# A change to a kernel

A Trainium2 kernel in raw Bass. Each change is traced through the code before it is run; then its result is given, and at the end why.

## The inputs

From the reference program:

~~~python
kernel_name = 'mk_prb_d1_jaxref_r8_b21353'
_drawn_inputs = setup_inputs
def setup_inputs(seed: int=0):
    np.random.seed(seed)
    _w = jnp.asarray
    def _L0_attn_setup():
        import jax, jax.numpy as jnp
        import numpy as np
        import math
        N_EMBED = 256
        N_HEAD = 16
        HEAD_DIM = N_EMBED // N_HEAD // 2
        LAYER = 2
        LAMBDA_INIT = 0.8 - 0.6 * math.exp(-0.3 * (LAYER - 1))
        B, T = (2, 256)
        EPS = 1e-05
        def _causal_sdpa(q, k, v):
            Tq = q.shape[2]
            scale = 1.0 / math.sqrt(q.shape[-1])
            scores = jnp.einsum('bhqd,bhkd->bhqk', q, k) * scale
            mask = jnp.tril(jnp.ones((Tq, Tq), dtype=bool))
            scores = jnp.where(mask, scores, -jnp.inf)
            probs = jax.nn.softmax(scores, axis=-1)
            return jnp.einsum('bhqk,bhkv->bhqv', probs, v)
        key = jax.random.key(seed)
        ks = jax.random.split(key, 7)
        s = 1.0 / math.sqrt(N_EMBED)
        return {'x': jax.random.normal(ks[0], (B, T, N_EMBED), dtype=jnp.float32), 'Wqkv': jax.random.normal(ks[1], (N_EMBED, 3 * N_EMBED), dtype=jnp.float32) * s, 'Wproj': jax.random.normal(ks[2], (N_EMBED, N_EMBED), dtype=jnp.float32) * s, 'lambda_q1': jax.random.normal(ks[3], (HEAD_DIM,), dtype=jnp.float32) * 0.1, 'lambda_k1': jax.random.normal(ks[4], (HEAD_DIM,), dtype=jnp.float32) * 0.1, 'lambda_q2': jax.random.normal(ks[5], (HEAD_DIM,), dtype=jnp.float32) * 0.1, 'lambda_k2': jax.random.normal(ks[6], (HEAD_DIM,), dtype=jnp.float32) * 0.1}
    _L0_attn_in = _L0_attn_setup()
    def _L0_ffn_setup():
        import jax, jax.numpy as jnp
        import numpy as np
        BF16 = jnp.bfloat16
        E4M3 = jnp.float8_e4m3fn
        FEATURES = 256
        HIDDEN = 1024
        B, S = (4, 256)
        def _qdot(x, w, out_dtype=BF16):
            return jnp.dot(x.astype(E4M3), w.astype(E4M3), preferred_element_type=out_dtype)
        key = jax.random.key(seed)
        k1, k2, k3 = jax.random.split(key, 3)
        x = jax.random.normal(k1, (B, S, FEATURES), dtype=BF16)
        w_gating = jax.random.normal(k2, (2, FEATURES, HIDDEN), dtype=jnp.float32) / np.sqrt(FEATURES)
        w_linear = jax.random.normal(k3, (HIDDEN, FEATURES), dtype=jnp.float32) / np.sqrt(HIDDEN)
        return {'x': x, 'w_gating': w_gating, 'w_linear': w_linear}
    _L0_ffn_in = _L0_ffn_setup()
    _d = {'L0_attn_x': _L0_attn_in['x'], 'L0_attn_Wqkv': _L0_attn_in['Wqkv'], 'L0_attn_Wproj': _L0_attn_in['Wproj'], 'L0_attn_lambda_q1': _L0_attn_in['lambda_q1'], 'L0_attn_lambda_k1': _L0_attn_in['lambda_k1'], 'L0_attn_lambda_q2': _L0_attn_in['lambda_q2'], 'L0_attn_lambda_k2': _L0_attn_in['lambda_k2'], 'L0_ffn_w_gating': _L0_ffn_in['w_gating'], 'L0_ffn_w_linear': _L0_ffn_in['w_linear']}
    _x0 = _d['L0_attn_x']
    _d['L0_attn_x'] = jax.random.normal(jax.random.fold_in(jax.random.key(seed), 1), (1, 1024, 256), dtype=_x0.dtype)
    del _x0
    return _d
def setup_inputs(seed=0):
    import zlib
    import numpy as np
    out = dict(_drawn_inputs(seed))
    spreads = {}
    factors = {'L0_attn_lambda_k1': 41.885, 'L0_attn_lambda_q2': 6.881, 'L0_attn_lambda_k2': 4.014}
    for name, (base, spread) in spreads.items():
        noise = np.random.default_rng([zlib.crc32(name.encode()), seed]).standard_normal(out[name].shape)
        drawn = base * np.exp(spread * noise) if base else spread * noise
        out[name] = jnp.asarray(drawn.astype(out[name].dtype))
    for name, factor in factors.items():
        out[name] = (out[name] * factor).astype(out[name].dtype)
    return out
~~~

## The kernel

This version passes the check below. Parts that the changes do not touch are left out, as marked.

~~~python
import math
from contextlib import ExitStack
import concourse.bass as bass
from concourse import mybir
ALU = mybir.AluOpType
ACT = mybir.ActivationFunctionType
AX_X = mybir.AxisListType.X
F32 = mybir.dt.float32
BF16 = mybir.dt.bfloat16
FP8 = mybir.dt.float8e4
P = 128
T = 1024
C = 256
TB = T // P
KC = C // P
HEADS = 16
DK = 8
DV = 16
HG = 4
J = 4
BR = 2
HID = 1024
HC = HID // P
HALF = 512
NPART = 3
ROWS = NPART * NPART * DK
ROWS_M = ROWS + NPART
VW = 32
UNIT = 3 * HALF
LAG = 6
EPS = 1e-5
# ... lines 32 to 37 stand in the diff
    [(2, 2, 256, 0), (6, 2, 768, 256), (7, 1, 896, 512), (5, 3, 640, 640), (4, 4, 512, 1024)],
]
DIAGONALS = [[(0, 512, 2), (640, 0, 1)], [], [(0, 256, 3), (640, 384, 2)]]
VALUE_ORDER = [(0, 0), (0, 3), (0, 2), (0, 1), (1, 0), (1, 1), (1, 2),
               (2, 0), (2, 4), (2, 3), (2, 2), (2, 1)]
STEPS = len(VALUE_ORDER)
LAST_OF_HALF = (7, 11)
class Own:
    def __init__(self, eng, sem):
        self.eng, self.sem, self.base, self.n = eng, sem, 0, 0
    def mark(self, ins):
        ins.then_inc(self.sem, 1)
        self.n += 1
    def wait(self):
        self.eng.wait_ge(self.sem, self.base + self.n)
    def step(self, ins):
        self.mark(ins)
        self.wait()
    def enter(self, i, per):
        self.entry, self.per = self.n, per
        self.base, self.n = i * per + self.entry, 0
    def leave(self, times):
        assert self.n == self.per, (self.n, self.per)
        self.base, self.n = 0, self.entry + times * self.per
def diff_attention_ffn_kernel(nc, x, w_qkv, w_proj, lq1, lk1, lq2, lk2, w_gating, w_linear, out):
    x_rows = x[0].rearrange("(b p) c -> p b c", p=P)
    out_rows = out[0].rearrange("(b p) c -> p b c", p=P)
    with ExitStack() as ctx:
        def sb(name, shape, dt):
            return ctx.enter_context(nc.sbuf_tensor(name, shape, dt))
        def sem(name):
            return ctx.enter_context(nc.semaphore(name))
        ps = ctx.enter_context(nc.psum_tensor("ps", [P, 8, HALF], F32))
        probs = sb("probs", [P, STEPS, UNIT], F32)
        arena = probs[:, :, :].rearrange("p s u -> p (s u)")
        taken = [0]
        def early(words):
            at = taken[0]
            taken[0] += words
            assert taken[0] <= STEPS * UNIT
            return arena[:, at:at + words]
        w_gate = early(2 * KC * HID).rearrange("p (g k h) -> p g k h", g=2, k=KC)
        w_lin = early(HC * C).rearrange("p (c n) -> p c n", c=HC)
        w_q = early(KC * 3 * C).rearrange("p (k n) -> p k n", k=KC)
# ... lines 82 to 87 stand in the diff
        w_gate8 = sb("w_gate8", [P, 2, KC, HID], FP8)
        w_lin8 = sb("w_lin8", [P, HC, C], FP8)
        w_p = sb("w_p", [P, 2, C], F32)
        lam_in = sb("lam_in", [P, 4, DK], F32)
        lam_w = sb("lam_w", [P, 16], F32)
        lam_junk = sb("lam_junk", [P, 2, DK], F32)
        neg_lam = sb("neg_lam", [P, 1], F32)
        stats = sb("stats", [P, TB, 6], F32)
        mean_var = sb("mean_var", [P, TB, 2], F32)
        rstd = sb("rstd", [P, 3, TB], F32)
        ident = sb("ident", [P, P], F32)
        rest = sb("rest", [P, 2, HALF], F32)
        gated = sb("gated", [P, 2, HALF], BF16)
        ffn = sb("ffn", [P, 2, 2 * HALF], BF16)
        v_all = sb("v_all", [P, HG, TB, J * VW], F32)
        v_now = sb("v_now", [P, TB, J * VW], F32)
        q_st = sb("q_st", [P, BR, J, T], BF16)
# ... lines 105 to 110 stand in the diff
        max_parts = sb("max_parts", [32, NPART, T], BF16)
        o_t = sb("o_t", [P, BR, 32, VW], F32)
        r_sum = sb("r_sum", [P, BR, 32], F32)
        attn = sb("attn", [P, BR, 32, DV], F32)
        diff_now = sb("diff_now", [P, 32, DV], F32)
        square = sb("square", [P, 32, DV], F32)
        ss_now = sb("ss_now", [P, 32], F32)
        diff = xn_t[:, :, :].rearrange("p k (b d) -> p (k b) d", d=DV).rearrange("p (g b) d -> p g b d", g=HG)
        ss = sb("ss", [P, HG, 32], F32)
        fin = arena[:, 0:2 * T].rearrange("p (b g d) -> p b g d", b=32, g=HG)
        out_t = arena[:, 2 * T:4 * T].rearrange("p (h t) -> p h t", h=2)
        y = arena[:, 4 * T:6 * T].rearrange("p (b c) -> p b c", b=TB)
        q_dram = nc.dram_tensor("q_parts", [BR, HEADS, NPART, DK, T], BF16, kind="Internal").ap()
        k_dram = nc.dram_tensor("k_parts", [BR, HEADS, NPART, NPART, DK, T], BF16, kind="Internal").ap()
        m_dram = nc.dram_tensor("m_parts", [HG * BR * J, NPART, T], BF16, kind="Internal").ap()
        x_in = [sem(f"x_in{b}") for b in range(TB)]
        wq_in, wg_in, wl_in, wp_in, lam_in_s = (sem(n) for n in (
            "wq_in", "wg_in", "wl_in", "wp_in", "lam_in_s"))
        ident_set, causal_set, ones_set, v_cleared, v_ones = (sem(n) for n in (
            "ident_set", "causal_set", "ones_set", "v_cleared", "v_ones"))
        dve_own, pool_own, act_own = sem("dve_own"), sem("pool_own"), sem("act_own")
        pool_went_on, dve_went_on = sem("pool_went_on"), sem("dve_went_on")
        var_ready, root_ready, xn_ready, xt_ready, xt_out, x8_ready = (sem(n) for n in (
            "var_ready", "root_ready", "xn_ready", "xt_ready", "xt_out", "x8_ready"))
        qk_ready, hi_ready, rest_ready, mid_ready, low_ready = (sem(n) for n in (
            "qk_ready", "hi_ready", "rest_ready", "mid_ready", "low_ready"))
        v_ready, v_out = sem("v_ready"), sem("v_out")
        parts_written = [sem("parts_written0"), sem("parts_written1")]
        w8_ready, up_ready, gelu_ready, hidden_ready, down_ready, ffn_out, res_ready = (sem(n) for n in (
# ... lines 140 to 148 stand in the diff
        v_set = [sem("v_set0"), sem("v_set1")]
        ms_ready, rms_ready, out_t_ready, y_ready, y_added, y_out = (sem(n) for n in (
            "ms_ready", "rms_ready", "out_t_ready", "y_ready", "y_added", "y_out"))
        block = ctx.enter_context(nc.Block())
        TENSORS = [("q", 0), ("k", 0), ("q", 1), ("k", 1)]
        FFN_ORDER = ([("up", 0, c) for c in range(HC)] + [("up", 1, 0), ("up", 1, 1), ("up", 1, 2), ("down", 0, 0)]
                     + [("up", 1, c) for c in range(3, HC)] + [("down", 1, 0)])
        def load_stack(sp, hg, br, arrived, with_max):
            heads = bass.ds(hg * J, J)
            for b in range(NPART):
                sp.dma_start(q_st[24 * b:24 * b + 24, br, :, :],
                             q_dram[br, heads].rearrange("h a d t -> (a d) h t")).then_inc(arrived[br], 16)
# ... lines 161 to 169 stand in the diff
                sp.dma_start(x_sb[:, b, :], x_rows[:, b, :]).then_inc(x_in[b], 16)
            for k in range(KC):
                sp.dma_start(w_q[:, k, :], w_qkv[k * P:(k + 1) * P, :]).then_inc(wq_in, 16)
            sp.dma_start(w_lin, w_linear.rearrange("(c p) n -> p c n", p=P)).then_inc(wl_in, 16)
            for j in range(J):
                for e in range(2):
                    sp.dma_start(w_p[32 * j + 16 * e:32 * j + 16 * e + 16, :, :],
                                 w_proj.rearrange("(p e j d) n -> e j d p n", p=2, e=2, j=J)[e, j]
                                 ).then_inc(wp_in, 16)
            for i, (kind, br) in enumerate(TENSORS):
                sp.wait_ge(low_ready, 4 + i + 1)
                for a in range(NPART):
                    if kind == "q":
                        sp.dma_start(q_dram[br, :, a], parts[:, i, a, :]).then_inc(parts_written[br], 16)
                    else:
                        for r in range(NPART):
                            sp.dma_start(k_dram[br, :, a, r], parts[:, i, a, :]).then_inc(parts_written[br], 16)
            sp.wait_ge(ones_set, 1)
# ... lines 188 to 207 stand in the diff
            sp.wait_ge(y_out, 64)
        @block.gpsimd
        def _(pool):
            own = Own(pool, pool_own)
            own.step(pool.memset(ident[:, :], 0.0))
            pool.affine_select(out=ident[:, :], in_=ident[:, :], pattern=[[-1, P]], compare_op=ALU.not_equal,
                               fill=1.0, base=0, channel_multiplier=1).then_inc(ident_set, 1)
            pool.wait_ge(ident_set, 1)
            pool.memset(k_st[64:96, :, :, :], 1.0).then_inc(ones_set, 1)
            pool.wait_ge(ones_set, 1)
# ... lines 218 to 227 stand in the diff
                                   x_sb[:, 4 * h:4 * h + 4, :].rearrange("p b c -> p (b c)"),
                                   ffn[:, h, :], ALU.add).then_inc(res_ready, 1)
            with pool.Fori(0, HG * BR) as g:
                for n in range(STEPS):
                    if not DIAGONALS[n // J]:
                        continue
                    pool.wait_ge(exp_done, g * STEPS + n + 1)
                    pool.sem_inc(pool_went_on, 1)
                    for at, stride, count in DIAGONALS[n // J]:
                        blocks, pattern = probs[:, n, at:at + P], [[1, P]]
                        if count > 1:
                            blocks = probs[:, n, at:at + stride * count].rearrange(
                                "p (k s) -> p k s", k=count)[:, :, 0:P]
                            pattern = [[0, count], [1, P]]
                        ins = pool.affine_select(out=blocks, in_=blocks, pattern=pattern, compare_op=ALU.is_ge,
                                                 fill=0.0, base=0, channel_multiplier=-1)
                    ins.then_inc(masked, 1)
        def mid(act, u):
            i, h = u % 4, u // 4
            act.wait_ge(rest_ready, u + 1)
            act.activation(parts[:, i, 1, h * HALF:(h + 1) * HALF], rest[:, u % 2, :], ACT.Copy
                           ).then_inc(mid_ready, 1)
        @block.scalar
        def _(act):
            own = Own(act, act_own)
            for g in range(2):
                for k in range(KC):
                    act.dma_start(w_gate[:, g, k, :], w_gating[g, k * P:(k + 1) * P, :]).then_inc(wg_in, 16)
            for n, v in enumerate((lq1, lk1, lq2, lk2)):
                act.dma_start(lam_in[:, n, :], v.partition_broadcast(P)).then_inc(lam_in_s, 16)
            act.wait_ge(var_ready, 1)
            act.activation(rstd[:, 1, :], rstd[:, 0, :], ACT.Sqrt).then_inc(root_ready, 1)
            for h in range(2):
                act.wait_ge(xt_ready, h + 1)
                act.activation(xn_t[:, :, h * HALF:(h + 1) * HALF], ps[:, 2 * h:2 * h + 2, :], ACT.Copy
                               ).then_inc(xt_out, 1)
            act.wait_ge(wg_in, 64)
            for g in range(2):
                for k in range(KC):
                    act.activation(w_gate8[:, g, k, :], w_gate[:, g, k, :], ACT.Copy, saturate=False
                                   ).then_inc(w8_ready, 1)
            for u in range(8):
                i, h = u % 4, u // 4
                cols = slice(h * HALF, (h + 1) * HALF)
                act.wait_ge(qk_ready, u + 1)
                act.activation(parts[:, i, 0, cols], ps[:, (4 + u) % 8, :], ACT.Copy).then_inc(hi_ready, 1)
                if u > 0:
                    mid(act, u - 1)
            mid(act, 7)
            act.wait_ge(wl_in, 16)
            act.activation(w_lin8[:, :, :], w_lin, ACT.Copy, saturate=False).then_inc(w8_ready, 1)
            act.wait_ge(v_ones, 1)
            for b in range(TB):
                act.wait_ge(v_ready, b // 2 + 1)
                act.activation(v_all[:, :, b, :].rearrange("p g (j w) -> p g j w", j=J)[:, :, :, 0:DV],
                               ps[:, 4 + b // 2, (b % 2) * C:(b % 2 + 1) * C].rearrange(
                                   "p (g j d) -> p g j d", g=HG, j=J), ACT.Copy).then_inc(v_out, 1)
# ... lines 285 to 291 stand in the diff
                    act.activation(gated[:, ups % 2, :], ps[:, bank, :], ACT.Gelu_apprx_tanh
                                   ).then_inc(gelu_ready, 1)
                    ups += 1
                else:
                    act.activation(ffn[:, h, :], ps[:, bank:bank + 2, :].rearrange("p b n -> p (b n)"), ACT.Copy
                                   ).then_inc(ffn_out, 1)
            act.wait_ge(dots_ready, 2)
            act.activation(lam_w[:, 2:4], lam_w[:, 0:2], ACT.Exp).then_inc(lam_exp, 1)
            with act.Fori(0, HG * BR) as g:
                for n in range(STEPS):
                    act.wait_ge(scores_ready, g * STEPS + n + 1)
                    act.activation(probs[:, n, :], ps[:, 3 * (n % 2):3 * (n % 2) + 3, :].rearrange(
# ... lines 304 to 309 stand in the diff
            for b in range(TB):
                dve.wait_ge(x_in[b], 16)
                own.mark(dve.bn_stats(stats[:, b, :], x_sb[:, b, :]))
            own.wait()
            for b in range(TB):
                own.mark(dve.bn_aggr(mean_var[:, b, :], stats[:, b, :]))
            own.wait()
            dve.tensor_scalar(rstd[:, 0, :], mean_var[:, :, 1], EPS, None, ALU.add).then_inc(var_ready, 1)
            dve.wait_ge(root_ready, 1)
            own.step(dve.reciprocal(rstd[:, 2, :], rstd[:, 1, :]))
            for b in range(TB):
                dve.tensor_scalar(xn[:, b, :], x_sb[:, b, :], mean_var[:, b, 0:1], rstd[:, 2, b:b + 1],
                                  ALU.subtract, ALU.mult).then_inc(xn_ready, 1)
            for h in range(2):
                dve.wait_ge(xt_out, h + 1)
                dve.tensor_copy(x8[:, :, h * HALF:(h + 1) * HALF], xn_t[:, :, h * HALF:(h + 1) * HALF],
                                saturate=False).then_inc(x8_ready, 1)
            def low(u):
                i, h = u % 4, u // 4
                dve.wait_ge(mid_ready, u + 1)
                cols = slice(h * HALF, (h + 1) * HALF)
                dve.tensor_tensor(parts[:, i, 2, cols], rest[:, u % 2, :], parts[:, i, 1, cols], ALU.subtract
                                  ).then_inc(low_ready, 1)
            for u in range(8):
                i, h = u % 4, u // 4
                if u >= 2:
                    dve.wait_ge(low_ready, u - 1)
                dve.wait_ge(hi_ready, u + 1)
                dve.tensor_tensor(rest[:, u % 2, :], ps[:, (4 + u) % 8, :],
                                  parts[:, i, 0, h * HALF:(h + 1) * HALF], ALU.subtract).then_inc(rest_ready, 1)
                if u > 0:
                    low(u - 1)
            low(7)
            dve.wait_ge(lam_in_s, 64)
            for n in range(2):
# ... lines 345 to 387 stand in the diff
            for h in range(2):
                dve.sem_inc(o_taken[h], 1)
            with dve.Fori(0, HG) as i:
                own.enter(i, 10)
                for br in range(BR):
                    for h in range(2):
                        dve.wait_ge(o_ready[h], i * BR + br + 1)
                        dve.transpose(o_t[:, br, 16 * h:16 * h + 16, :].rearrange("p b w -> p (b w)"),
                                      ps[:, 6 + h, :]).then_inc(o_taken[h], 1)
                        if br == 1:
                            dve.tensor_copy(v_now[:, 4 * h:4 * h + 4, :],
                                            v_all[:, bass.ds((i + 1) % HG, 1), 4 * h:4 * h + 4, :]
                                            ).then_inc(v_set[h], 1)
                    dve.wait_ge(o_taken[1], i * BR + br + 2)
                    own.step(dve.reciprocal(r_sum[:, br, :], o_t[:, br, :, DV]))
                    own.mark(dve.tensor_tensor(attn[:, br, :, :], o_t[:, br, :, 0:DV],
                                               r_sum[:, br, :].unsqueeze(2).broadcast_to([P, 32, DV]), ALU.mult))
                own.wait()
                own.step(dve.tensor_scalar(diff_now[:, :, :], attn[:, 1, :, :], neg_lam[:, 0:1], None, ALU.mult))
                own.step(dve.tensor_tensor(diff_now[:, :, :], diff_now[:, :, :], attn[:, 0, :, :], ALU.add))
                own.mark(dve.tensor_copy(diff[:, bass.ds(i, 1), :, :].rearrange("p g b d -> p (g b) d"),
                                         diff_now[:, :, :]))
                own.step(dve.tensor_tensor(square[:, :, :], diff_now[:, :, :], diff_now[:, :, :], ALU.mult))
                own.step(dve.tensor_reduce(ss_now[:, :], square[:, :, :], AX_X, ALU.add))
                own.step(dve.tensor_copy(ss[:, bass.ds(i, 1), :].rearrange("p g b -> p (g b)"), ss_now[:, :]))
                own.leave(HG)
            own.wait()
            f = 1.0 / (1.0 - LAMBDA_INIT) ** 2
            dve.tensor_scalar(ss[:, :, :], ss[:, :, :], f / DV, EPS * f, ALU.mult, ALU.add).then_inc(ms_ready, 1)
            dve.wait_ge(rms_ready, 1)
            own.step(dve.reciprocal(ss[:, :, :], ss[:, :, :]))
            for g in range(HG):
                own.mark(dve.tensor_tensor(fin[:, :, g, :], diff[:, g, :, :],
                                           ss[:, g, :].unsqueeze(2).broadcast_to([P, 32, DV]), ALU.mult))
            own.wait()
            for p in range(2):
                dve.transpose(out_t[:, p, :], fin[:, :, 2 * p:2 * p + 2, :].rearrange("p b g d -> p b (g d)")
                              ).then_inc(out_t_ready, 1)
            dve.wait_ge(res_ready, 2)
            for b in range(4):
                dve.wait_ge(y_ready, b + 1)
                dve.tensor_tensor(y[:, 2 * b:2 * b + 2, :].rearrange("p b c -> p (b c)"), ps[:, b, :],
                                  x_sb[:, 2 * b:2 * b + 2, :].rearrange("p b c -> p (b c)"), ALU.add
                                  ).then_inc(y_added, 1)
        @block.tensor
        def _(pe):
            pe.wait_ge(ident_set, 1)
            for b in range(TB):
                pe.wait_ge(xn_ready, b + 1)
                for k in range(KC):
                    ins = pe.transpose(ps[:, 2 * (b // 4) + k, (b % 4) * P:(b % 4 + 1) * P],
                                       xn[:, b, k * P:(k + 1) * P], ident[:, :])
                if b % 4 == 3:
                    ins.then_inc(xt_ready, 1)
            pe.wait_ge(wq_in, 32)
            for u in range(8):
                i, h = u % 4, u // 4
                pe.wait_ge(xt_out, h + 1)
                for k in range(KC):
                    ins = pe.matmul(ps[:, (4 + u) % 8, :], w_q[:, k, i * P:(i + 1) * P],
                                    xn_t[:, k, h * HALF:(h + 1) * HALF], start=(k == 0), stop=(k == KC - 1))
                ins.then_inc(qk_ready, 1)
            for b in range(TB):
                pe.wait_ge(rest_ready, b // 2 + 1)
                for k in range(KC):
                    ins = pe.matmul(ps[:, 4 + b // 2, (b % 2) * C:(b % 2 + 1) * C],
                                    xn_t[:, k, b * P:(b + 1) * P], w_q[:, k, 2 * C:3 * C],
                                    start=(k == 0), stop=(k == KC - 1))
                if b % 2 == 1:
                    ins.then_inc(v_ready, 1)
            pe.wait_ge(x8_ready, 2)
            pe.wait_ge(w8_ready, 5)
            pe.wait_ge(rest_ready, 8)
# ... lines 461 to 471 stand in the diff
                            ins = pe.matmul(ps[:, bank + g, :], w_gate8[:, g, k, c * P:(c + 1) * P],
                                            x8[:, k, h * HALF:(h + 1) * HALF], start=(k == 0), stop=(k == KC - 1))
                    ups += 1
                    released.append((hidden_ready, ups))
                else:
                    pe.wait_ge(hidden_ready, (h + 1) * HC)
                    for b in range(4):
                        for cc in range(HC):
                            tok = (4 * h + b) * P
                            ins = pe.matmul(ps[:, bank + b // 2, (b % 2) * C:(b % 2 + 1) * C],
                                            hidden[:, cc, tok:tok + P], w_lin8[:, cc, :],
# ... lines 483 to 511 stand in the diff
                    bank = 3 * (n % 2) + at // HALF
                    ins = pe.matmul(ps[:, bank, at % HALF:at % HALF + wide * P],
                                    k_st[0:ROWS_M, br, j, kb * P:(kb + 1) * P],
                                    q_st[0:ROWS_M, br, j, q0:q0 + wide * P], start=True, stop=True)
                ins.then_inc(scores_ready, 1)
            def values(i, n):
                br, m = n // STEPS, n % STEPS
                u, which = VALUE_ORDER[m]
                kb, wide, q0, at = PIECES[u][which]
                half = q0 // HALF
                if u == 1:
                    pe.wait_ge(exp_done, i * (BR * STEPS) + br * STEPS + 2 * J)
                else:
                    pe.wait_ge(masked, i * (BR * 2 * J) + br * 2 * J + (J if u == 0 else 2 * J))
                if m < 2:
                    pe.wait_ge(o_taken[m], i * BR + br + 1)
                if br == 0 and m in (0, 8):
                    pe.wait_ge(v_set[m // 8], i + 1)
                for j in range(J):
                    ins = pe.matmul(ps[32 * j:32 * j + 32, 6 + half, q0 % HALF:q0 % HALF + wide * P],
                                    v_now[:, kb, 32 * j:32 * j + 32], probs[:, u * J + j, at:at + wide * P],
                                    start=(m < 2), stop=(m in LAST_OF_HALF), skip_group_check=True)
                if m in LAST_OF_HALF:
                    ins.then_inc(o_ready[LAST_OF_HALF.index(m)], 1)
            for n in range(LAG):
                scores(0, n)
            with pe.Fori(0, HG - 1) as i:
                for n in range(BR * STEPS):
                    if n + LAG < BR * STEPS:
                        scores(i, n + LAG)
                    else:
                        scores(i + 1, n + LAG - BR * STEPS)
                    values(i, n)
            for n in range(BR * STEPS):
                if n + LAG < BR * STEPS:
                    scores(HG - 1, n + LAG)
                values(HG - 1, n)
            pe.wait_ge(wp_in, 16 * 8)
            pe.wait_ge(out_t_ready, 2)
            for b in range(TB):
                for p in range(2):
                    ins = pe.matmul(ps[:, b // 2, (b % 2) * C:(b % 2 + 1) * C], out_t[:, p, b * P:(b + 1) * P],
                                    w_p[:, p, :], start=(p == 0), stop=(p == 1))
                if b % 2 == 1:
                    ins.then_inc(y_ready, 1)
_INS = ["L0_attn_x", "L0_attn_Wqkv", "L0_attn_Wproj", "L0_attn_lambda_q1", "L0_attn_lambda_k1",
        "L0_attn_lambda_q2", "L0_attn_lambda_k2", "L0_ffn_w_gating", "L0_ffn_w_linear"]
def kernel(**inputs):
# ... lines 560 to 568 left out
    out = nc.dram_tensor("out", (1, T, C), F32, kind="ExternalOutput").ap()
# ... lines 570 to 572 left out
~~~

## The check

Each version is built for the chip and then run in the instruction-level simulator with its race detector on. The run must end, and the outputs must be finite and agree with the reference within bounds. A version can fail by a data race, a semaphore race, a deadlock, NaN or inf, wrong values, a read of memory that it has not written, or a refusal by the build. The simulator fills memory that was never written with NaN and refuses most reads of bytes that still belong to an earlier tile. The race detector takes semaphore waits and drains, with what follows from them, as order. Queue order serves between TensorE's matmuls and transposes, except in the row-tile case below; on another engine it does not order a compute instruction's write after an earlier compute instruction's read, whatever the distance. It also counts as data races, when nothing orders them, two engines on one PSUM bank and 32-partition quadrant, reads included; two matmuls from different row tiles of one tiling mode into one bank and quadrant; and two Pool instructions in which different Q7 cores both read or both write the same 16 partitions, the cores being counted from each operand's start partition. A wait on an engine's compute instruction covers its earlier compute instructions. Most reads of SBUF or PSUM bytes last written under another tensor's name are refused, padding included.

## Change 1, to the kernel above

~~~diff
--- before.py
+++ after.py
@@ -32,6 +32,9 @@
 LAMBDA_INIT = 0.8 - 0.6 * math.exp(-0.3)
 SCALE = 1.0 / math.sqrt(DK)
 NEG = -3.0e38
+MARGIN = 1.02
+SAFE = 40.0
+FFN_BEFORE_NORMS = 1
 PIECES = [
     [(0, 4, 0, 0), (3, 1, 384, 512), (1, 3, 128, 640), (0, 4, 512, 1024)],
     [(1, 4, 512, 0), (2, 4, 512, 512), (3, 4, 512, 1024)],
@@ -82,6 +85,7 @@
         xn = early(TB * C).rearrange("p (b c) -> p b c", b=TB)
         parts = early(4 * NPART * T // 2).bitcast(BF16).rearrange("p (i a t) -> p i a t", i=4, a=NPART)
         hidden = sb("hidden", [P, HC, T], FP8)
+        squares = sb("squares", [P, 4, T], BF16)
         x_sb = sb("x_sb", [P, TB, C], F32)
         xn_t = sb("xn_t", [P, KC, T], F32)
         x8 = sb("x8", [P, KC, T], FP8)
@@ -105,6 +109,10 @@
         k_st = sb("k_st", [P, BR, J, T], BF16)
         causal = sb("causal", [P, T], BF16)
         max_junk = sb("max_junk", [P, 2, T], BF16)
+        picks = sb("picks", [P, BR, HG * BR * J], BF16)
+        k_most = sb("k_most", [32, 4], F32)
+        most = sb("most", [32, 2, 32], F32)
+        flag = sb("flag", [1, 2], mybir.dt.int32)
         max_now = sb("max_now", [P, BR, TB, J], F32)
         max_all = sb("max_all", [P, TB, HG * BR * J], F32)
         max_rest = early(2 * T)[0:32, :].rearrange("p (a t) -> p a t", a=2)
@@ -140,9 +148,12 @@
             "w8_ready", "up_ready", "gelu_ready", "hidden_ready", "down_ready", "ffn_out", "res_ready"))
         dots_ready, lam_exp, lam_ready = sem("dots_ready"), sem("lam_exp"), sem("lam_ready")
         st_in = [sem("stack0_in"), sem("stack1_in")]
-        row_scores, row_taken, max_ready, max_t, m_ready, m_written = (sem(n) for n in (
-            "row_scores", "row_taken", "max_ready", "max_t", "m_ready", "m_written"))
-        st2_in = [sem("stack0_in2"), sem("stack1_in2")]
+        row_scores, row_taken, max_ready, max_t, m_written = (sem(n) for n in (
+            "row_scores", "row_taken", "max_ready", "max_t", "m_written"))
+        row_st_in = [sem("row_stack0_in"), sem("row_stack1_in")]
+        again_in = [sem("again0_in"), sem("again1_in")]
+        picks_set, squared, norms_ready, bound_ready, flag_ready, max_split, zeros_set = (sem(n) for n in (
+            "picks_set", "squared", "norms_ready", "bound_ready", "flag_ready", "max_split", "zeros_set"))
         scores_ready, exp_done, masked = sem("scores_ready"), sem("exp_done"), sem("masked")
         o_ready = [sem("o_ready0"), sem("o_ready1")]
         o_taken = [sem("o_taken0"), sem("o_taken1")]
@@ -161,9 +172,11 @@
             sp.dma_start(k_st[0:ROWS, br, :, :],
                          k_dram[br, heads].rearrange("h b a d t -> (b a d) h t")).then_inc(arrived[br], 16)
             if with_max:
-                sp.dma_start(q_st[ROWS:ROWS_M, br, :, :],
-                             m_dram[bass.ds(hg * (BR * J) + br * J, J)].rearrange("h a t -> a h t")
-                             ).then_inc(arrived[br], 16)
+                load_m(sp, hg, br)
+        def load_m(sp, hg, br):
+            sp.dma_start(q_st[ROWS:ROWS_M, br, :, :],
+                         m_dram[bass.ds(hg * (BR * J) + br * J, J)].rearrange("h a t -> a h t")
+                         ).then_inc(st_in[br], 16)
         @block.sync
         def _(sp):
             for b in range(TB):
@@ -188,20 +201,29 @@
             for br in range(BR):
                 sp.wait_ge(parts_written[br], 16 * (NPART + NPART * NPART))
                 load_stack(sp, 0, br, st_in, False)
-            with sp.Fori(1, HG) as i:
+            sp.wait_ge(flag_ready, 1)
+            with sp.If(sp.value_load(flag[0:1, 0:1], min_val=0, max_val=1) == 1):
                 for br in range(BR):
-                    sp.wait_ge(row_scores, i * (BR * J * TB) + (br - 1) * J * TB)
-                    load_stack(sp, i, br, st_in, False)
-            sp.wait_ge(m_ready, 1)
+                    sp.wait_ge(st_in[br], 64)
+                    sp.sem_inc(row_st_in[br], 64)
+                with sp.Fori(1, HG) as i:
+                    for br in range(BR):
+                        sp.wait_ge(row_scores, i * (BR * J * TB) + (br - 1) * J * TB)
+                        load_stack(sp, i, br, row_st_in, False)
+                sp.wait_ge(row_scores, HG * BR * J * TB)
+                for br in range(BR):
+                    load_stack(sp, 0, br, again_in, False)
+                for br in range(BR):
+                    sp.wait_ge(again_in[br], 64)
+                sp.wait_ge(max_split, 1)
             sp.dma_start(m_dram, max_parts[:, :, :]).then_inc(m_written, 16)
             sp.wait_ge(m_written, 16)
-            sp.wait_ge(row_scores, HG * BR * J * TB)
             for br in range(BR):
-                load_stack(sp, 0, br, st2_in, True)
+                load_m(sp, 0, br)
             with sp.Fori(1, HG) as i:
                 for br in range(BR):
                     sp.wait_ge(scores_ready, i * (BR * STEPS) + (br - 1) * STEPS)
-                    load_stack(sp, i, br, st2_in, True)
+                    load_stack(sp, i, br, st_in, True)
             for b in range(4):
                 sp.wait_ge(y_added, b + 1)
                 sp.dma_start(out_rows[:, 2 * b:2 * b + 2, :], y[:, 2 * b:2 * b + 2, :]).then_inc(y_out, 16)
@@ -218,10 +240,24 @@
             own.step(pool.memset(v_all[:, :, :, :], 0.0))
             pool.memset(v_all[:, :, :, :].rearrange("p g b (j w) -> p (g b j) w", j=J)[:, :, DV:DV + 1], 1.0
                         ).then_inc(v_ones, 1)
+            own.step(pool.memset(picks[:, :, :], 0.0))
+            for br in range(BR):
+                v = picks[:, br, :].rearrange("p (g s j) -> p g s j", g=HG, s=BR)[:, :, br, :]
+                own.step(pool.memset(v, 1.0))
+                own.step(pool.affine_select(out=v, in_=v, pattern=[[-J * DK, HG], [-DK, J]], compare_op=ALU.is_ge,
+                                            fill=0.0, base=0, channel_multiplier=1))
+                pool.affine_select(out=v, in_=v, pattern=[[J * DK, HG], [DK, J]], compare_op=ALU.is_ge,
+                                   fill=0.0, base=DK - 1, channel_multiplier=-1).then_inc(picks_set, 1)
+                pool.wait_ge(picks_set, br + 1)
             own.step(pool.memset(causal[:, :], 0.0))
             pool.affine_select(out=causal[:, T - P:T], in_=causal[:, T - P:T], pattern=[[-1, P]],
                                compare_op=ALU.is_ge, fill=NEG, base=0, channel_multiplier=1
                                ).then_inc(causal_set, 1)
+            for u in range(8):
+                i, cols = u % 4, slice(u // 4 * HALF, (u // 4 + 1) * HALF)
+                pool.wait_ge(hi_ready, u + 1)
+                pool.tensor_tensor(squares[:, i, cols], parts[:, i, 0, cols], parts[:, i, 0, cols], ALU.mult
+                                   ).then_inc(squared, 1)
             for h in range(2):
                 pool.wait_ge(ffn_out, h + 1)
                 pool.tensor_tensor(x_sb[:, 4 * h:4 * h + 4, :].rearrange("p b c -> p (b c)"),
@@ -285,7 +321,7 @@
             ups = 0
             for s, (kind, h, c) in enumerate(FFN_ORDER):
                 act.wait_ge(up_ready, s + 1)
-                bank = 2 * (s % 4)
+                bank = 2 * ((s + 2) % 4)
                 if kind == "up":
                     if ups >= 2:
                         act.wait_ge(hidden_ready, ups - 1)
@@ -304,6 +340,20 @@
                         "p b n -> p (b n)"), ACT.Exp, scale=SCALE).then_inc(exp_done, 1)
             act.wait_ge(ms_ready, 1)
             act.activation(ss[:, :, :], ss[:, :, :], ACT.Sqrt).then_inc(rms_ready, 1)
+        def bound(dve, own):
+            dve.wait_ge(norms_ready, 1)
+            q2 = ps[0:32, 0:2, :].rearrange("p b n -> p (b n)")
+            own.mark(dve.tensor_reduce(k_most[:, 0:1], ps[0:32, 2:4, :].rearrange("p b n -> p (b n)"), AX_X, ALU.max))
+            own.step(dve.tensor_reduce(k_most[:, 1:2], q2, AX_X, ALU.max))
+            dve.wait_ge(zeros_set, 1)
+            dve.tensor_scalar(max_parts[:, 0, :], q2, k_most[:, 0:1], -0.5 * MARGIN, ALU.add, ALU.mult
+                              ).then_inc(bound_ready, 1)
+            own.step(dve.tensor_tensor(most[:, 0, 0:1], k_most[:, 0:1], k_most[:, 1:2], ALU.add))
+            own.step(dve.transpose(most[:, 1, :], most[:, 0, :]))
+            own.step(dve.tensor_reduce(k_most[0:1, 2:3], most[0:1, 1, :], AX_X, ALU.max))
+            own.step(dve.tensor_scalar(k_most[0:1, 3:4], k_most[0:1, 2:3], 2.0 * SAFE / (MARGIN * SCALE), -1.0,
+                                       ALU.is_le, ALU.mult))
+            dve.tensor_scalar(flag[0:1, 0:1], k_most[0:1, 3:4], 1.0, None, ALU.add).then_inc(flag_ready, 1)
         @block.vector
         def _(dve):
             own = Own(dve, dve_own)
@@ -345,43 +395,49 @@
                 dve.tensor_tensor_reduce(out=lam_junk[:, n, :], in0=lam_in[:, 2 * n, :], in1=lam_in[:, 2 * n + 1, :],
                                          scale=1.0, scalar=0.0, op0=ALU.mult, op1=ALU.add,
                                          accum_out=lam_w[:, n:n + 1]).then_inc(dots_ready, 1)
+            dve.memset(max_parts[:, :, :], 0.0).then_inc(zeros_set, 1)
+            own.step(dve.memset(most[:, :, :], 0.0))
             ups = 0
             for s, (kind, h, c) in enumerate(FFN_ORDER):
                 if kind == "up":
                     dve.wait_ge(gelu_ready, ups + 1)
-                    dve.tensor_tensor(hidden[:, c, h * HALF:(h + 1) * HALF], ps[:, 2 * (s % 4) + 1, :],
+                    dve.tensor_tensor(hidden[:, c, h * HALF:(h + 1) * HALF], ps[:, 2 * ((s + 2) % 4) + 1, :],
                                       gated[:, ups % 2, :], ALU.mult, saturate=False).then_inc(hidden_ready, 1)
                     ups += 1
+                if s == FFN_BEFORE_NORMS:
+                    bound(dve, own)
             dve.wait_ge(lam_exp, 1)
             own.step(dve.tensor_tensor(lam_w[:, 4:5], lam_w[:, 3:4], lam_w[:, 2:3], ALU.subtract))
             own.step(dve.tensor_scalar(neg_lam[:, :], lam_w[:, 4:5], -LAMBDA_INIT, None, ALU.add))
-            dve.wait_ge(causal_set, 1)
-            dve.sem_inc(row_taken, 2)
-            with dve.Fori(0, HG) as i:
-                for br in range(BR):
-                    for j in range(J):
-                        for b in range(TB):
-                            w = (br * J + j) * TB + b
-                            keys = P * (b + 1)
-                            dve.wait_ge(row_scores, i * (BR * J * TB) + w + 1)
-                            dve.wait_ge(row_taken, i * (BR * J * TB) + w + 1)
-                            dve.sem_inc(dve_went_on, 1)
-                            dve.tensor_tensor_reduce(
-                                out=max_junk[:, w % 2, 0:keys],
-                                in0=ps[:, 2 * (w % 2):2 * (w % 2) + 2, :].rearrange("p b n -> p (b n)")[:, 0:keys],
-                                in1=causal[:, T - keys:T], scale=1.0, scalar=NEG, op0=ALU.add, op1=ALU.max,
-                                accum_out=max_now[:, br, b, j:j + 1]).then_inc(row_taken, 1)
-                    dve.wait_ge(row_taken, i * (BR * J * TB) + (br + 1) * J * TB + 2)
-                    dve.tensor_copy(max_all[:, :, bass.ds(i * (BR * J) + br * J, J)],
-                                    max_now[:, br, :, :]).then_inc(max_ready, 1)
-            dve.wait_ge(max_t, 1)
-            high = ps[0:32, 4:6, :].rearrange("p b n -> p (b n)")
-            own.step(dve.tensor_scalar(max_rest[:, 0, :], high, -1.0, None, ALU.mult))
-            own.step(dve.tensor_copy(max_parts[:, 0, :], max_rest[:, 0, :]))
-            own.step(dve.tensor_tensor(max_rest[:, 1, :], max_rest[:, 0, :], max_parts[:, 0, :], ALU.subtract))
-            own.step(dve.tensor_copy(max_parts[:, 1, :], max_rest[:, 1, :]))
-            dve.tensor_tensor(max_parts[:, 2, :], max_rest[:, 1, :], max_parts[:, 1, :], ALU.subtract
-                              ).then_inc(m_ready, 1)
+            dve.wait_ge(flag_ready, 1)
+            with dve.If(dve.value_load(flag[0:1, 0:1], min_val=0, max_val=1) == 1):
+                dve.wait_ge(causal_set, 1)
+                dve.sem_inc(row_taken, 2)
+                with dve.Fori(0, HG) as i:
+                    for br in range(BR):
+                        for j in range(J):
+                            for b in range(TB):
+                                w = (br * J + j) * TB + b
+                                keys = P * (b + 1)
+                                dve.wait_ge(row_scores, i * (BR * J * TB) + w + 1)
+                                dve.wait_ge(row_taken, i * (BR * J * TB) + w + 1)
+                                dve.sem_inc(dve_went_on, 1)
+                                dve.tensor_tensor_reduce(
+                                    out=max_junk[:, w % 2, 0:keys],
+                                    in0=ps[:, 2 * (w % 2):2 * (w % 2) + 2, :].rearrange("p b n -> p (b n)")[:, 0:keys],
+                                    in1=causal[:, T - keys:T], scale=1.0, scalar=NEG, op0=ALU.add, op1=ALU.max,
+                                    accum_out=max_now[:, br, b, j:j + 1]).then_inc(row_taken, 1)
+                        dve.wait_ge(row_taken, i * (BR * J * TB) + (br + 1) * J * TB + 2)
+                        dve.tensor_copy(max_all[:, :, bass.ds(i * (BR * J) + br * J, J)],
+                                        max_now[:, br, :, :]).then_inc(max_ready, 1)
+                dve.wait_ge(max_t, 1)
+                high = ps[0:32, 4:6, :].rearrange("p b n -> p (b n)")
+                own.step(dve.tensor_scalar(max_rest[:, 0, :], high, -1.0, None, ALU.mult))
+                own.step(dve.tensor_copy(max_parts[:, 0, :], max_rest[:, 0, :]))
+                own.step(dve.tensor_tensor(max_rest[:, 1, :], max_rest[:, 0, :], max_parts[:, 0, :], ALU.subtract))
+                own.step(dve.tensor_copy(max_parts[:, 1, :], max_rest[:, 1, :]))
+                dve.tensor_tensor(max_parts[:, 2, :], max_rest[:, 1, :], max_parts[:, 1, :], ALU.subtract
+                                  ).then_inc(max_split, 1)
             dve.wait_ge(v_out, TB)
             for h in range(2):
                 dve.tensor_copy(v_now[:, 4 * h:4 * h + 4, :], v_all[:, 0, 4 * h:4 * h + 4, :]).then_inc(v_set[h], 1)
@@ -461,11 +517,13 @@
             ups = 0
             released = []
             for s, (kind, h, c) in enumerate(FFN_ORDER):
-                if s in (2, 3):
+                if s == 0:
                     pe.wait_ge(v_out, TB)
+                if s == 2:
+                    pe.wait_ge(bound_ready, 1)
                 if s >= 4:
                     pe.wait_ge(*released[s - 4])
-                bank = 2 * (s % 4)
+                bank = 2 * ((s + 2) % 4)
                 if kind == "up":
                     for g in range(2):
                         for k in range(KC):
@@ -483,29 +541,40 @@
                                             start=(cc == 0), stop=(cc == HC - 1))
                     released.append((ffn_out, h + 1))
                 ins.then_inc(up_ready, 1)
+                if s == FFN_BEFORE_NORMS:
+                    pe.wait_ge(picks_set, BR)
+                    pe.wait_ge(squared, 8)
+                    for t in range(2):
+                        for half in range(2):
+                            for br in range(BR):
+                                ins = pe.matmul(ps[0:32, 2 * t + half, :], picks[:, br, :],
+                                                squares[:, 2 * br + t, half * HALF:(half + 1) * HALF],
+                                                start=(br == 0), stop=(br == BR - 1))
+                    ins.then_inc(norms_ready, 1)
             for s in range(len(FFN_ORDER) - 4, len(FFN_ORDER)):
                 pe.wait_ge(*released[s])
-            with pe.Fori(0, HG) as i:
-                for br in range(BR):
-                    pe.wait_ge(st_in[br], i * 64 + 64)
-                    for j in range(J):
-                        for b in range(TB):
-                            w = (br * J + j) * TB + b
-                            pe.wait_ge(row_taken, i * (BR * J * TB) + w + 1)
-                            for h in range(b // 4 + 1):
-                                n = min(HALF, P * (b + 1) - h * HALF)
-                                ins = pe.matmul(ps[:, 2 * (w % 2) + h, 0:n], q_st[0:ROWS, br, j, b * P:(b + 1) * P],
-                                                k_st[0:ROWS, br, j, h * HALF:h * HALF + n], start=True, stop=True)
-                            ins.then_inc(row_scores, 1)
-            pe.wait_ge(max_ready, HG * BR)
-            for b in range(TB):
-                ins = pe.transpose(ps[0:32, 4 + b // 4, (b % 4) * P:(b % 4 + 1) * P], max_all[:, b, :], ident[:, :])
-            ins.then_inc(max_t, 1)
-            pe.wait_ge(m_ready, 1)
+            pe.wait_ge(flag_ready, 1)
+            with pe.If(pe.value_load(flag[0:1, 0:1], min_val=0, max_val=1) == 1):
+                with pe.Fori(0, HG) as i:
+                    for br in range(BR):
+                        pe.wait_ge(row_st_in[br], i * 64 + 64)
+                        for j in range(J):
+                            for b in range(TB):
+                                w = (br * J + j) * TB + b
+                                pe.wait_ge(row_taken, i * (BR * J * TB) + w + 1)
+                                for h in range(b // 4 + 1):
+                                    n = min(HALF, P * (b + 1) - h * HALF)
+                                    ins = pe.matmul(ps[:, 2 * (w % 2) + h, 0:n], q_st[0:ROWS, br, j, b * P:(b + 1) * P],
+                                                    k_st[0:ROWS, br, j, h * HALF:h * HALF + n], start=True, stop=True)
+                                ins.then_inc(row_scores, 1)
+                pe.wait_ge(max_ready, HG * BR)
+                for b in range(TB):
+                    ins = pe.transpose(ps[0:32, 4 + b // 4, (b % 4) * P:(b % 4 + 1) * P], max_all[:, b, :], ident[:, :])
+                ins.then_inc(max_t, 1)
             def scores(i, n):
                 br, u, j = n // STEPS, n % STEPS // J, n % J
                 if n % STEPS == 0:
-                    pe.wait_ge(st2_in[br], i * 80 + 80)
+                    pe.wait_ge(st_in[br], i * 80 + 80)
                 if not (isinstance(i, int) and i == 0 and n < 2):
                     pe.wait_ge(exp_done, i * (BR * STEPS) + n - 1)
                 for kb, wide, q0, at in PIECES[u]:
~~~

### Trace

1. Hunks in order.
   - Constants MARGIN, SAFE and FFN_BEFORE_NORMS are added.
   - SBUF: `squares`, `picks`, `k_most`, `most` and `flag` are added.
   - Semaphores: `m_ready` and `st2_in` go. `row_st_in`, `again_in`, `picks_set`, `squared`, `norms_ready`, `bound_ready`, `flag_ready`, `max_split` and `zeros_set` come.
   - `load_m` is split out and increments `st_in`.
   - SP: the row-max stack loads go under an If on `flag`, and later loads use `st_in`.
   - Pool: builds `picks` and the squares of the high parts.
   - ACT: the FFN bank becomes `2 * ((s + 2) % 4)`.
   - DVE: `bound` is added, `max_parts` and `most` are cleared, and the row maximum goes under an If.
   - PE: the FFN banks rotate, the norm matmuls go into banks 0-3, the row scores go under an If, and `scores` waits on `st_in`.

2. Space, in bytes per partition.
   - `probs` 73728; `hidden`, `squares`, `x_sb` and `xn_t` 32768, giving 106496.
   - `x8` 2048, `w_gate8` 4096, `w_lin8` 2048, `w_p` 2048, `ident` 512, giving 117248.
   - `rest` 4096, `gated` 2048, `ffn` 4096, `v_all` 16384, `v_now` 4096, giving 147968.
   - `q_st` and `k_st` 32768, `causal` 2048, `max_junk` 4096, `max_all` 1024, `max_parts` 6144, giving 194048.
   - `o_t` 8192, `attn` 4096, `diff_now` 2048, `square` 2048, giving 210432.
   - Small tensors: 128+64+64+4+192+64+96+256+128+512+256+128+16+256+8 = 2172.
   - The total is 212604. The Trainium skill's SBUF page gives about 208 KiB usable on trn2, which is 212992. Rounding `neg_lam`, `k_most` and `flag` up to 32 bytes adds 68. It fits, narrowly.

3. `picks`: are the ones in the right places? The two selects keep p - 32g - 8j >= 0 and 32g + 8j + 7 - p >= 0, so p//8 = 4g + j. Column g·8 + br·4 + j matches the `m_dram` index `hg * (BR * J) + br * J + j`. Each Pool step waits on `own` or `picks_set`, and all start at partition 0.

4. `squares` reads `parts[:, i, 0, cols]` after `hi_ready` u+1. `parts` lies in the `probs` arena, which the exponentials overwrite. Could an exponential come first? PE waits `squared` 8 before the norms, and scores come later on PE, so `exp_done` work follows. That wait closes it.

5. PSUM during the FFN.
   - s=0 uses bank 4 and s=1 uses bank 6, after `pe.wait_ge(v_out, TB)` at s=0 has freed the V banks 4-7.
   - The norms write banks 0-3, last read by the `rest` subtractions. `pe.wait_ge(rest_ready, 8)` precedes them, and each of those followed its `hi_ready`.
   - s=2 uses bank 0 and waits `bound_ready`. That increment sits on the last DVE read of banks 0-1, and the read of banks 2-3 is an earlier DVE instruction, so the wait covers it.
   - s=4 returns to bank 4 with released[0].
   - ACT and DVE use the same (s + 2) formula.

6. Does `bound` stall the FFN? DVE calls it after s=1's `hidden`, waiting on `norms_ready`, which PE gives after s=1 with `picks_set` 2 and `squared` 8. Neither Pool count needs `bound`. No cycle here.

7. `bound` arithmetic.
   - `max_parts[:, 0, :]` becomes -0.51·(q² + max k²), after `zeros_set`.
   - `most` was cleared whole before the transpose reads it. Row 0 of the transpose holds the 32 sums.
   - `flag` = 1 - (sum <= 2·40/(1.02·0.35355) = 221.8).
   - Each dependent DVE step follows an `own.step`. `flag` is read only after `flag_ready`.

8. Which way does the branch go for these inputs? Layer-normed x times weights scaled by 1/16 gives q and k elements of about unit variance. A squared norm over 8 dimensions has mean 8 and, over 32768 head rows (16 heads × 2 branches × 1024 tokens), a maximum near 35. The largest sum is near 70, far below 221.8. The spread factors touch only the lambdas. So `flag` is 0 and every If body is skipped.

9. Skipped path on SP: after `flag_ready`, `m_dram` is written from `max_parts`. `load_m` then raises each `st_in` from 64 to 80, meeting `pe.wait_ge(st_in[br], i * 80 + 80)` at i=0. Skipped `row_scores` and `max_ready` have no waiters outside the Ifs. Stack loads for i=1 wait `scores_ready` 12, then 24. These agree.

10. Skipped path on DVE: which increments does later code still count? Inside the If stand four calls: `own.step(dve.tensor_scalar(max_rest[:, 0, :], ...`, `own.step(dve.tensor_copy(max_parts[:, 0, :], ...`, `own.step(dve.tensor_tensor(max_rest[:, 1, :], ...` and `own.step(dve.tensor_copy(max_parts[:, 1, :], ...`.
    - `Own.mark` does `ins.then_inc(self.sem, 1)` on the device and `self.n += 1` in Python.
    - Python traces the body once, so n grows by 4 whatever the flag holds. On the device the four increments are skipped.
    - No Else branch, `sem_inc` on `dve_own` or change of `own.n` follows the If. The next lines are `dve.wait_ge(v_out, TB)` and the `v_now` copies.

11. Following the four missing counts.
    - Let N be Python's count at the If's end; `dve_own` holds N-4. `own.enter(i, 10)` sets entry = N, and at i=0 base = N.
    - The two transposes and the `o_taken[1]` wait proceed. Then `own.step(dve.reciprocal(r_sum[:, br, :], ...))` raises the semaphore to N-3 and waits for N+1.
    - Only DVE increments `dve_own`, and DVE stands at that wait. Nothing supplies the missing 4.

12. What others do then: PE goes on until `pe.wait_ge(o_taken[m], i * BR + br + 1)` needs counts from later transposes and stops. ACT stops on `scores_ready`, and SP on `scores_ready` or `y_added`. The outputs are never written.

13. Remaining places: the taken path (`again_in`, `row_st_in` 64 by `sem_inc`, `max_split`) is not run with these inputs. The new matmuls are bf16 with K=128, M=32, N=512, each inside one bank. The DVE reductions have at most one PSUM input each.

14. Weighing: steps 2 to 9 show no fault met earlier; the closest of those is the space sum, which fits. The fault of steps 10 and 11 needs only `flag` = 0, and the numbers give that a threefold margin. It holds on every schedule, so the forecast is a hang at the first `own.step` of the vector engine's attention loop.

Verdict before the run: it deadlocks (chance of passing: 4 in 100).

### Result

The version deadlocked.

~~~text
DeadlockException: Deadlock detected!
simulate(): machine quiescent with 8 timeline(s) still parked — deadlock:
  Core 0: DVE waits for an instruction of its own.
  The program has branches, so an instruction said to be still to come may never run.
  Core 0: DVE is stuck at I-1141 (TensorTensor, kernel.py:459): dve_own (Sem118) is 27 and must be >= 31. DVE I-1135 (Reciprocal, kernel.py:458) adds 1 on each pass of its loop, and DVE is stuck in that loop at I-1141; 14 more instructions would add to it.
  Core 0: PL is stuck at I-331 (EventSemaphore, just before kernel.py:278): exp_done (Sem167) is 31 and must be >= 33. ACT I-488 (Activation, kernel.py:339) adds 1 on each pass of its loop, and ACT is stuck in that loop at I-516; 11 more instructions would add to it.
  Core 0: PE is stuck at I-1843 (RegisterAlu, just before kernel.py:600): o_taken0 (Sem171) is 2 and must be >= 3. DVE I-1129 (StreamTranspose, kernel.py:451) adds 1 on each pass of its loop, and DVE is stuck in that loop at I-1141; 1 more instruction would add to it.
  Core 0: ACT is stuck at I-516 (Activation, kernel.py:339): scores_ready (Sem166) is 31 and must be >= 32. PE I-1831 (Matmult, kernel.py:582) adds 1 on each pass of its loop, and PE is stuck in that loop at I-1843; 41 more instructions would add to it.
  Core 0: SP is stuck at I-2410 (FusedRegOps, just before kernel.py:170): scores_ready (Sem166) is 31 and must be >= 36. PE I-1831 (Matmult, kernel.py:5
~~~

## Trying a fix

Steps 10 and 11 found this fault: four `own.step` calls in the skipped If raised Python's count only, so `dve_own (Sem118) is 27 and must be >= 31`. The repair must keep `dve_own` out of the branch; `max_split` can order those steps, counted only inside it.

~~~diff
--- before.py
+++ after.py
@@ -216,5 +216,5 @@
                 for br in range(BR):
                     sp.wait_ge(again_in[br], 64)
-                sp.wait_ge(max_split, 1)
+                sp.wait_ge(max_split, 5)
             sp.dma_start(m_dram, max_parts[:, :, :]).then_inc(m_written, 16)
             sp.wait_ge(m_written, 16)
@@ -433,8 +433,13 @@
                 dve.wait_ge(max_t, 1)
                 high = ps[0:32, 4:6, :].rearrange("p b n -> p (b n)")
-                own.step(dve.tensor_scalar(max_rest[:, 0, :], high, -1.0, None, ALU.mult))
-                own.step(dve.tensor_copy(max_parts[:, 0, :], max_rest[:, 0, :]))
-                own.step(dve.tensor_tensor(max_rest[:, 1, :], max_rest[:, 0, :], max_parts[:, 0, :], ALU.subtract))
-                own.step(dve.tensor_copy(max_parts[:, 1, :], max_rest[:, 1, :]))
+                dve.tensor_scalar(max_rest[:, 0, :], high, -1.0, None, ALU.mult).then_inc(max_split, 1)
+                dve.wait_ge(max_split, 1)
+                dve.tensor_copy(max_parts[:, 0, :], max_rest[:, 0, :]).then_inc(max_split, 1)
+                dve.wait_ge(max_split, 2)
+                dve.tensor_tensor(max_rest[:, 1, :], max_rest[:, 0, :], max_parts[:, 0, :], ALU.subtract
+                                  ).then_inc(max_split, 1)
+                dve.wait_ge(max_split, 3)
+                dve.tensor_copy(max_parts[:, 1, :], max_rest[:, 1, :]).then_inc(max_split, 1)
+                dve.wait_ge(max_split, 4)
                 dve.tensor_tensor(max_parts[:, 2, :], max_rest[:, 1, :], max_parts[:, 1, :], ALU.subtract
                                   ).then_inc(max_split, 1)
~~~

With no `own` call left in the If, Python's count and `dve_own` agree whichever way `flag` falls. On the taken path each split step waits on the one before, and SP waits for all five increments. No space is added. The remaining risk is a race or wrong values that the hang hid in the later attention loops or the bound; the counts of `st_in` and the layout of `picks` agree, so a pass is likely. Chance of passing: 88 in 100.

The patched version passed the check.

The run ends and the outputs agree, so `own.n` and `dve_own` match once the branch is skipped. With `flag` at 0 the new `max_split` waits, 1 to 5, stay unexecuted, so their order rests on the code; the patched version was not run on a chip. The patch cures the fault and gives up no overlap and no part of the change. The printed lines show no other `own` call under an If. Keeping `dve_own` out of the branch is one repair, not the only possible one: by the same rule, an Else branch that raised `dve_own` by 4 would also keep the two counts equal.

## Why change 1 failed

The rule comes from the code, and the message confirms it: a count kept while the kernel is built matches its semaphore as long as every counted instruction runs as often as it is counted. In the passing kernel those four calls stood outside any branch, so both counts moved together.

A chip would hang as well: the Trainium skill's page on debugging hangs lists unsatisfiable semaphore waits as a cause.

The trace in hindsight. The forecast of a hang was right. Steps 10 and 11 decided it, and both hold.

Step 8 rested on an estimate of the largest norms; a `dve_own` of 27 confirms that the If was skipped. Reaching the attention loop also settles the doubts on space and on a stall in `bound`. The trace named no second fault, and the pass of the patched version shows none on the skipped path. Step 13 left the taken branch unexamined, and it is still not run.

To carry over. When code moves under a runtime branch, check each counter kept in Python while the kernel is built: semaphore increments inside a skipped body still advance it, and a later wait based on it falls short by exactly that number.
